# A change to a kernel

A Trainium2 kernel in raw Bass. Each change is traced through the code before it is run; then its result is given, and at the end why.

## The inputs

From the reference program:

~~~python
kernel_name = 'mk_adaln_ffn_d1_seqx_r4_1ecc4f'
~~~

The reference program's inputs, by name, type and shape:

~~~text
x: float32 [8, 256, 1024]
itok_B_2_6: int32 [8]
L0_cond_W_gate: float32 [2752, 1024]
L0_cond_W_up: float32 [2752, 1024]
L0_cond_W_down: float32 [1024, 2752]
L0_cond_A_gate: float32 [1, 16, 16, 1024]
L0_cond_B_gate: float32 [1, 16, 2752, 16]
L0_cond_A_up: float32 [1, 16, 16, 1024]
L0_cond_B_up: float32 [1, 16, 2752, 16]
L0_cond_A_down: float32 [1, 16, 16, 2752]
L0_cond_B_down: float32 [1, 16, 1024, 16]
L0_ffn_W_gate: float32 [1024, 8]
L0_ffn_b_gate: float32 [8]
L0_ffn_W_e: float32 [8, 1024, 1024]
L0_ffn_b_e: float32 [8, 1024]
~~~

## The kernel

This version passes the check below. Parts that the changes do not touch are left out, as marked.

~~~python
from contextlib import ExitStack
import concourse.bass as bass
from concourse import mybir
F32 = mybir.dt.float32
F32R = mybir.dt.float32r
BF16 = mybir.dt.bfloat16
I32 = mybir.dt.int32
U32 = mybir.dt.uint32
ALU = mybir.AluOpType
ACT = mybir.ActivationFunctionType
AX = mybir.AxisListType
T = 2048
H = 1024
F = 2752
NG = 4
NC = 22
NU = 65
S2 = 43
NE = 8
NB = 39
NBP = 40
RW = 3
XAT = [S2 + 4, S2 + 7, S2 + 10, S2 + 13]
EARLY = {(0, 0): S2 + 3, (0, 1): S2 + 5, (0, 2): S2 + 7, (0, 3): S2 + 9, (0, 4): S2 + 15, (0, 5): S2 + 16,
         (0, 6): S2 + 17, (0, 7): S2 + 18, (1, 0): S2 + 19, (1, 1): S2 + 20, (1, 2): S2 + 21}
class Jobs:
    def __init__(self):
        self.jobs = []
    def add(self, key, fn, *args):
        self.jobs.append((key, len(self.jobs), fn, args))
    def run(self, eng):
        for _, _, fn, args in sorted(self.jobs, key=lambda j: j[:2]):
            fn(eng, *args)
def unit_gate(g, c):
    return g * NU + 2 * c
def unit_up(g, c):
    return g * NU + (2 * c + 1 if c < NC - 1 else 2 * c)
def unit_down(g, h, j):
    return g * NU + S2 + 11 * h + j
def piece_list():
# ... lines 41 to 54 left out
def build(nc, xp, xn, wp, agu, bgu, bdn, itok, wgt, bg, we, be, cst_f, cst_i, ident_d, ut_d, out):
    pieces = piece_list()
    at = {p: i for i, p in enumerate(pieces)}
    LT = [(q, h, h) for q in range(12) for h in range(2)]
    LT += [(12 + t, 0, t % 2) for t in range(4)] + [(12 + t, 1, t % 2) for t in range(4)]
    LT_AT = {(q, h): m for m, (q, h, _) in enumerate(LT)}
    NP = len(pieces)
    ctx = ExitStack()
    with ctx:
        def sb(name, shape, dt):
            return ctx.enter_context(nc.sbuf_tensor(name, shape, dt))
        def sem(name):
            return ctx.enter_context(nc.semaphore(name))
        XO, AO = 0, 8192
        BO = AO + 21 * 1024 + 512
        LO = BO + 2 * 512
        LA = 38 * 32 + 96
        RN = LO + 2 * LA
        R = sb("R", [128, RN], F32R)
        ring = sb("ring", [128, RW * 2048], F32R)
        TT = sb("TT", [96, 3, 512], F32R)
# ... lines 76 to 78 left out
        ybuf = sb("ybuf", [128, 4, 1024], F32)
        sbuf2 = sb("sbuf2", [128, 4, 512], F32)
        ytp = sb("ytp", [128, 1024], F32)
        ident = sb("ident", [128, 128], F32)
        ut = sb("ut", [128, 256], BF16)
        cf = sb("cf", [128, 512], F32)
        ci = sb("ci", [128, 32], F32)
        wg_s = sb("wg_s", [128, 8, 8], F32)
        bg_s = sb("bg_s", [128, 8], F32)
        Lg = sb("Lg", [128, 16, 8], F32)
        mx = sb("mx", [128, 16, 8], F32)
        mi = sb("mi", [128, 16, 8], U32)
# ... lines 91 to 95 left out
        gidx = sb("gidx", [128, NBP], U32)
        sidx = sb("sidx", [128, NBP], U32)
        meta = sb("meta", [128, 128], I32)
        oE = sb("oE", [128, NBP], F32R)
        msk = sb("msk", [128, 16, 8], BF16)
        posi = sb("posi", [128, 3, 32], U32)
        PS = ctx.enter_context(nc.psum_tensor("PS", [128, 8, 512], F32))
        def x_t(part, k):
            return R[:, XO + part * 4096 + k * 512: XO + part * 4096 + (k + 1) * 512]
        def act_t(c, part):
            o = AO + c * 1024 + part * 512
            return R[:, o:o + 512]
        def b_t(slot):
            return R[0:96, BO + slot * 512: BO + (slot + 1) * 512]
        def a_t(b):
            return R[:, LO + b * LA: LO + (b + 1) * LA]
        def ring_t(n, part):
            o = (n % RW) * 2048 + part * 1024
            return ring[:, o:o + 1024]
        def s_w_t(e, k, part):
            o = (e % 2) * 16384 + k * 2048 + part * 1024
            return R[:, o:o + 1024]
        s_c = sem("s_c")
        s_cb = sem("s_cb")
# ... lines 120 to 131 left out
        s_ya, s_yd = sem("s_ya"), sem("s_yd")
        s_yst = sem("s_yst")
        s_lt, s_lc, s_lg, s_L = sem("s_lt"), sem("s_lc"), sem("s_lg"), sem("s_L")
        s_x0 = sem("s_x0")
        s_v = sem("s_v")
        s_m = sem("s_m")
        s_rk = sem("s_rk")
        s_oh, s_pm, s_meta = sem("s_oh"), sem("s_pm"), sem("s_meta")
        s_b0, s_bd, s_bias = sem("s_b0"), sem("s_bd"), sem("s_bias")
        s_gd = [sem(f"s_gd{i}") for i in range(3)]
        s_tp, s_tc, s_tlo = sem("s_tp"), sem("s_tc"), sem("s_tlo")
        s_blk, s_zr, s_sc = sem("s_blk"), sem("s_zr"), sem("s_sc")
        y_d = nc.dram_tensor("y_scratch", (T, H), F32).ap()
        tok1 = cf[:, 0:16]
        io8 = cf[:, 16:24]
        io40 = cf[:, 24:64]
        thr = cf[:, 64:80]
        tri = cf[:, 80:144]
        io128 = cf[:, 144:272]
        dump = cf[:, 272:273]
        ecol = cf[:, 273:274]
        pcol = cf[:, 274:275]
        cB = ci[:, 0:22]
        cD = ci[:, 22:24]
        block = ctx.enter_context(nc.Block())
        @block.sync
        def _(sp):
            def load(i):
                kind, a, b = pieces[i]
                if i >= RW:
                    sp.wait_ge(s_lo, i - RW + 1)
                if kind == "x":
                    src = xp[a * 4 + b]
                elif kind == "w":
                    src = wp[b]
                else:
                    src = we[a, b]
                sp.dma_start(raw[:, i % RW, :], src).then_inc(s_raw[i % RW], 16)
            load(0)
            load(1)
            sp.dma_start(lorai[:, :], itok.partition_broadcast(128)).then_inc(s_c, 16)
            sp.dma_start(ci[:, :], cst_i).then_inc(s_c, 16)
            load(2)
            for dst, src in ((ident[:, :], ident_d), (ut[:, :], ut_d), (cf[:, :], cst_f), (wg_s[:, :, :], wgt),
                             (bg_s[:, :], bg.partition_broadcast(128))):
                sp.dma_start(dst, src).then_inc(s_cb, 16)
            for i in range(RW, len(pieces)):
                load(i)
        pool = Jobs()
        def ioa(ap):
            return bass.IndirectOffsetOnAxis(ap=ap, axis=0)
        def gather_a(e, g):
            if g == 0:
                e.wait_ge(s_idx, 3)
            else:
                e.wait_ge(s_ll, 2 * g)
            for b in range(2):
                e.indirect_dma_start(out=araw[:, b, :], out_offset=None, in_=agu,
                                     in_offset=ioa(idx_a[:, 2 * g + b:2 * g + b + 1])).then_inc(s_ar, 16)
        def gather_b(e, g, i):
            n = g * 26 + i
            if n >= 2:
                e.wait_ge(s_bl, n - 1)
            if i < NC:
                for b in range(2):
                    e.indirect_dma_start(out=braw[:, n % 2, b * 256:(b + 1) * 256], out_offset=None, in_=bgu,
                                         in_offset=ioa(idx_b[0:96, 2 * g + b, i:i + 1])).then_inc(s_braw[n % 2], 16)
            else:
                h, b = divmod(i - NC, 2)
                e.indirect_dma_start(out=braw[:, n % 2, :], out_offset=None, in_=bdn,
                                     in_offset=ioa(idx_d[0:96, 2 * g + b, h:h + 1])).then_inc(s_braw[n % 2], 16)
        def braw_value(n):
            return 16 * sum(2 if m % 26 < NC else 1 for m in range(n % 2, n + 1, 2))
        def b_use(g, i):
            if i < NC:
                return unit_up(g, i)
            return unit_down(g, (i - NC) // 2, 10)
        def store_y(e, g):
            e.wait_ge(s_ya, 4 * (g + 1))
            e.wait_ge(s_yd, 4 * (g + 1))
            e.dma_start(y_d[g * 512:(g + 1) * 512, :].rearrange("(t p) n -> p t n", p=128),
                        ybuf[:, :, :]).then_inc(s_yst, 16)
        def copy_x(e, g):
            e.dma_start(out[g * 512:(g + 1) * 512, :], xn[g * 512:(g + 1) * 512, :]).then_inc(s_x0, 16)
            if g == 0:
                e.dma_start(out[T:T + 128, :], xn[0:128, :]).then_inc(s_x0, 16)
        for g in range(NG):
            pool.add(g * NU - 30, gather_a, g)
            for i in range(26):
                n = g * 26 + i
                p2 = n - 2
                pool.add(b_use(p2 // 26, p2 % 26) - 6 if n >= 2 else -20, gather_b, g, i)
            pool.add(g * NU + 10, lambda e, g=g: (e.wait_ge(s_pe, g * NU + 6), copy_x(e, g)))
            pool.add(g * NU + NU - 0.5, store_y, g)
        def gather_y(e, b):
            if b == 0:
                e.wait_ge(s_yst, 16 * NG)
                e.wait_ge(s_pm, 2)
                e.wait_ge(s_x0, 16 * (NG + 1))
                e.wait_ge(s_lt, 32)
            if b >= 3:
                e.wait_ge(s_tp, b - 2)
            e.indirect_dma_start(out=ybuf[:, b % 3, :], out_offset=None, in_=y_d,
                                 in_offset=ioa(gidx[:, b:b + 1])).then_inc(s_gd[b % 3], 16)
        def y_lo(e, b):
            e.wait_ge(s_tc, b + 1)
            e.tensor_tensor(ring_t(b % 2, 1), ytp[:, :], ring_t(b % 2, 0), ALU.subtract).then_inc(s_tlo, 1)
        def scatter(e, b):
            e.wait_ge(s_zr, b + 1)
            if b:
                e.wait_ge(s_sc, 16 * b)
            e.indirect_dma_start(out=out, out_offset=ioa(sidx[:, b:b + 1]),
                                 in_=sbuf2[:, 2 * (b % 2):2 * (b % 2) + 2, :].rearrange("p a n -> p (a n)"),
                                 in_offset=None, compute_op=ALU.add).then_inc(s_sc, 16)
        act = Jobs()
        dve = Jobs()
        def arrived(e, i):
            e.wait_ge(s_raw[i % RW], 16 * (i // RW + 1))
        def piece_dst(i, part):
            kind, a, b = pieces[i]
            if kind == "x":
                o = XO + part * 4096 + b * 1024
                return R[:, o:o + 1024]
            if kind == "e":
                return s_w_t(a, b, part)
            return ring_t(a * NU + b, part)
        def early_after(e, k):
            j = 8 * e + k - 4
            return unit_down(NG - 1, 1, j) if j >= 0 else unit_up(NG - 1, NC - 1)
        def split_hi(e, i):
# ... lines 262 to 269 left out
            elif a > 0:
                e.wait_ge(s_pe, (a - 1) * NU + S2)
            e.activation(piece_dst(i, 0), raw[:, i % RW, :], ACT.Copy).then_inc(s_hi, 1)
        def split_lo(e, i):
            e.wait_ge(s_hi, i + 1)
            e.tensor_tensor(piece_dst(i, 1), raw[:, i % RW, :], piece_dst(i, 0), ALU.subtract).then_inc(s_lo, 1)
        for i, (kind, a, b) in enumerate(pieces):
            if kind == "w":
# ... lines 278 to 285 left out
            dve.add(key + 0.55, split_lo, i)
        def grp(ap, off):
            return ap[:, 0:38 * 32].rearrange("p (q m) -> p q m", m=32)[:, :, off:off + 16]
        def a_hi(e, g):
            e.wait_ge(s_ar, 32 * (g + 1))
            e.wait_ge(s_init, 1)
            if g:
                e.wait_ge(s_pe, unit_down(g - 1, 0, 1) + 1)
            for b in range(2):
                e.activation(grp(a_t(b), 0), araw[:, b, :].rearrange("p (q m) -> p q m", m=16),
                             ACT.Copy).then_inc(s_lh, 1)
        def a_lo(e, g):
            for b in range(2):
                e.wait_ge(s_lh, 2 * g + b + 1)
                e.tensor_tensor(grp(a_t(b), 16), araw[:, b, :].rearrange("p (q m) -> p q m", m=16),
                                grp(a_t(b), 0), ALU.subtract).then_inc(s_ll, 1)
        def b_hi(e, n):
            e.wait_ge(s_braw[n % 2], braw_value(n))
            if n >= 2:
                e.wait_ge(s_pe, b_use((n - 2) // 26, (n - 2) % 26) + 1)
            e.activation(b_t(n % 2), braw[:, n % 2, :], ACT.Copy).then_inc(s_bh, 1)
        def b_lo(e, n):
            e.wait_ge(s_bh, n + 1)
            m = b_t(n % 2)[32:64, :]
            e.tensor_tensor(m, braw[32:64, n % 2, :], m, ALU.subtract).then_inc(s_bl, 1)
        def t_hi(e, g):
            e.wait_ge(s_t, 2 * g + 1)
            for q in range(2):
                for r in range(2):
                    e.activation(TT[32 * r:32 * r + 32, q, :], PS[32 * q:32 * q + 32, 2, :], ACT.Copy,
                                 scale=0.5).then_inc(s_th, 1)
        def t_lo(e, g):
            e.wait_ge(s_th, 6 * g + 4)
            for q in range(2):
                e.scalar_tensor_tensor(out=TT[64:96, q, :], in0=PS[32 * q:32 * q + 32, 2, :], scalar=0.5,
                                       in1=TT[0:32, q, :], op0=ALU.mult, op1=ALU.subtract).then_inc(s_tl, 1)
        def td_hi(e, g):
            e.wait_ge(s_t, 2 * g + 2)
            for r in range(2):
                e.activation(TT[32 * r:32 * r + 32, 2, :], PS[0:32, 4, :], ACT.Copy, scale=0.5).then_inc(s_th, 1)
        def td_lo(e, g):
            e.wait_ge(s_th, 6 * g + 6)
            e.scalar_tensor_tensor(out=TT[64:96, 2, :], in0=PS[0:32, 4, :], scalar=0.5, in1=TT[0:32, 2, :],
                                   op0=ALU.mult, op1=ALU.subtract).then_inc(s_tl, 1)
        def silu(e, g, c):
            n = g * NC + c
# ... lines 332 to 341 left out
        def gated(e, g, c):
# ... lines 343 to 346 left out
            if c < NC - 1:
                e.wait_ge(s_pe, unit_up(g, c) + 1)
                e.tensor_tensor(sbuf2[:, 2 + c % 2, :], sbuf2[:, c % 2, :], PS[:, 2 * (c % 2) + 1, :],
                                ALU.mult).then_inc(s_a, 1)
            else:
                e.wait_ge(s_u21, g + 1)
                e.tensor_tensor(sbuf2[0:64, 2 + c % 2, :], sbuf2[0:64, c % 2, :], sbuf2[0:64, 2, :],
                                ALU.mult).then_inc(s_a, 1)
        def act_hi(e, g, c):
            n = g * NC + c
            e.wait_ge(s_a, n + 1)
            p = 128 if c < NC - 1 else 64
            e.activation(act_t(c, 0)[0:p, :], sbuf2[0:p, 2 + c % 2, :], ACT.Copy).then_inc(s_ah, 1)
        def act_lo(e, g, c):
            n = g * NC + c
            e.wait_ge(s_ah, n + 1)
            if c < NC - 1:
                dst, p = act_t(c, 1), 128
            else:
                dst, p = act_t(c, 0)[64:128, :], 64
            e.tensor_tensor(dst, sbuf2[0:p, 2 + c % 2, :], act_t(c, 0)[0:p, :], ALU.subtract).then_inc(s_act, 1)
        def y_out(e, g, h, tt, s):
            if tt < 3:
                e.wait_ge(s_z, g * 6 + h * 3 + tt + 1)
            else:
                e.wait_ge(s_pe, unit_down(g, h, 10) + 1)
            if g and h == 0:
                e.wait_ge(s_yst, 16 * g)
                e.wait_ge(s_lt, 8 * g)
            dst = ybuf[:, tt, h * 512:(h + 1) * 512]
            if s is s_ya:
                e.activation(dst, PS[:, 4 * h + tt, :], ACT.Copy).then_inc(s, 1)
            else:
                e.tensor_copy(dst, PS[:, 4 * h + tt, :]).then_inc(s, 1)
        def lt_banks(q):
            return ((5, 6), 7) if q < 12 else ((0, 1), 2 + q % 4 // 2)
        def lt_copy(e, m):
            q, h, slot = LT[m]
            e.wait_ge(s_lt, m + 1)
            if m >= 2:
                e.wait_ge(s_lg, m - 1)
            e.activation(ytp[:, slot * 512:(slot + 1) * 512], PS[:, lt_banks(q)[0][slot], :], ACT.Copy).then_inc(s_lc, 1)
        def l_add(e, q):
            e.wait_ge(s_lg, LT_AT[q if q < 12 else q | 1, 1] + 1)
            if q == 0:
                e.wait_ge(s_cb, 80)
            col = 8 * (q % 4)
            e.tensor_tensor(Lg[:, q, :], PS[:, lt_banks(q)[1], col:col + 8], bg_s[:, :], ALU.add).then_inc(s_L, 1)
            e.wait_ge(s_L, 3 * q + 1)
            e.max(mx[:, q, :], Lg[:, q, :]).then_inc(s_L, 1)
            e.wait_ge(s_L, 3 * q + 2)
            e.max_index(mi[:, q, :], mx[:, q, :], Lg[:, q, :]).then_inc(s_L, 1)
        for g in range(NG):
            a_key = -4.0 if g == 0 else unit_down(g - 1, 0, 3)
            act.add(a_key, a_hi, g)
            dve.add(a_key, a_lo, g)
# ... lines 403 to 419 left out
            for tt in range(4):
                q = 4 * g + tt
                if g < NG - 1:
                    for h in range(2):
                        act.add(unit_gate(g + 1, tt + 1) + 0.06, lt_copy, LT_AT[q, h])
                    dve.add(unit_up(g + 1, tt + 1) + 0.06, l_add, q)
                else:
                    act.add(unit_down(g, 1, tt + 1) + 0.06, lt_copy, LT_AT[q, 0])
                    act.add(unit_down(g, 1, 10) + 0.2, lt_copy, LT_AT[q, 1])
                    dve.add(unit_down(g, 1, 10) + 0.3, l_add, q)
        bias_raw = araw[:, :, :].rearrange("p b n -> p (b n)")[:, 0:1024]
        bias = R[:, 32768:33792]
        def load_bias(e):
            e.wait_ge(s_ll, 2 * NG)
            e.memset(bias_raw, 0.0).then_inc(s_b0, 1)
            e.wait_ge(s_b0, 1)
            e.dma_start(bias_raw[0:8, :], be).then_inc(s_bd, 16)
            e.dma_start(bias_raw[32:40, :], be).then_inc(s_bd, 16)
        def bias_hi(e):
            e.wait_ge(s_bd, 32)
            e.wait_ge(s_pe, NG * NU)
            e.activation(bias, bias_raw, ACT.Copy).then_inc(s_bias, 1)
        def bias_lo(e):
            e.wait_ge(s_bias, 1)
            e.tensor_tensor(bias[32:64, :], bias_raw[32:64, :], bias[32:64, :], ALU.subtract).then_inc(s_bias, 1)
        pool.add(NG * NU - 8, load_bias)
        act.add(NG * NU + 30, bias_hi)
        dve.add(NG * NU + 30, bias_lo)
        def blk_hi(e, b):
            e.wait_ge(s_tp, b + 1)
            if b >= 2:
                e.wait_ge(s_blk, b)
            if b == 0:
                e.wait_ge(s_pm, 2)
                e.wait_ge(s_meta, 1)
            tp = PS[:, 2 * (b % 2):2 * (b % 2) + 2, :].rearrange("p a n -> p (a n)")
            if b:
                e.wait_ge(s_tlo, b)
            e.activation(ytp[:, :], tp, ACT.Copy)
            e.activation(ring_t(b % 2, 0), tp, ACT.Copy).then_inc(s_tc, 1)
        def blk_out(e, b):
            e.wait_ge(s_blk, b + 2)
            if b >= 2:
                e.wait_ge(s_sc, 16 * (b - 1))
            z = PS[:, 4 + 2 * (b % 2):6 + 2 * (b % 2), :]
            e.activation(sbuf2[:, 2 * (b % 2):2 * (b % 2) + 2, :], z, ACT.Relu, scale=0.5).then_inc(s_zr, 1)
        @block.gpsimd
        def _(e):
            e.memset(R[:, LO:RN].bitcast(F32), 0.0).then_inc(s_init, 1)
            pool.run(e)
            for b in range(3):
                gather_y(e, b)
            y_lo(e, 0)
            for b in range(NB):
                if b + 1 < NB:
                    y_lo(e, b + 1)
                if b + 3 < NB:
                    gather_y(e, b + 3)
                scatter(e, b)
            e.wait_ge(s_sc, 16 * NB)
        @block.scalar
        def _(e):
            act.run(e)
            for b in range(NB):
                blk_hi(e, b)
                if b:
                    blk_out(e, b - 1)
            blk_out(e, NB - 1)
        RT = ytp
        OB = ring[:, 0:32 * NBP].rearrange("p (q b) -> p q b", b=NBP)
        OR = ring[:, 32 * NBP:32 * NBP + 4096].rearrange("p (q r) -> p q r", r=128)
        @block.vector
        def _(e):
            n = [0]
            def link(ins):
                n[0] += 1
                ins.then_inc(s_v, 1)
                e.wait_ge(s_v, n[0])
# ... lines 498 to 505 left out
            e.scalar_tensor_tensor(out=idx_d[:, :, :], in0=l3.to_broadcast([128, 8, 2]), scalar=32.0,
                                   in1=cD.rearrange("p (o c) -> p o c", o=1).to_broadcast([128, 8, 2]),
                                   op0=ALU.mult, op1=ALU.add).then_inc(s_idx, 3)
            dve.run(e)
            def bc(ap, shape):
                return ap.to_broadcast(shape)
            idf = RT[:, 0:32].rearrange("p (t s) -> p t s", s=2)
            oh = [RT[:, 32 + 128 * s:160 + 128 * s].rearrange("p (t e) -> p t e", e=8) for s in range(2)]
            e.wait_ge(s_L, 48)
            link(e.tensor_copy(idf, mi[:, :, 0:2]))
            for s in range(2):
                link(e.tensor_tensor(oh[s], bc(io8.rearrange("p (o e) -> p o e", o=1), [128, 16, 8]),
                                     bc(idf[:, :, s:s + 1], [128, 16, 8]), ALU.is_equal))
            e.tensor_tensor(msk[:, :, :], oh[0], oh[1], ALU.add).then_inc(s_m, 1)
            e.wait_ge(s_rk, 1)
            rk = PS[:, 0, 0:136].rearrange("p (t e) -> p t e", e=8)
            cmp1 = RT[:, 288:416].rearrange("p (e j) -> p e j", j=16)
            cmp2 = RT[:, 288:352].rearrange("p (e j) -> p e j", j=8)
            nb, cb, base, ne = (RT[:, 416 + 8 * i:424 + 8 * i] for i in range(4))
            link(e.tensor_copy(ne, rk[:, 16, :]))
            link(e.tensor_tensor(cmp1, bc(ne.rearrange("p (e o) -> p e o", o=1), [128, 8, 16]),
                                 bc(thr.rearrange("p (o j) -> p o j", o=1), [128, 8, 16]), ALU.is_gt))
            link(e.tensor_reduce(nb, cmp1, AX.X, ALU.add))
            link(e.tensor_tensor(cmp2, bc(nb.rearrange("p (o j) -> p o j", o=1), [128, 8, 8]),
                                 tri.rearrange("p (e j) -> p e j", j=8), ALU.mult))
            link(e.tensor_reduce(cb, cmp2, AX.X, ALU.add))
            link(e.tensor_tensor(base, cb, nb, ALU.subtract))
            R2 = RT[:, 448:576].rearrange("p (t e) -> p t e", e=8)
            link(e.scalar_tensor_tensor(out=R2, in0=bc(base.rearrange("p (o e) -> p o e", o=1), [128, 16, 8]),
                                        scalar=128.0, in1=rk[:, 0:16, :], op0=ALU.mult, op1=ALU.add))
            pos = RT[:, 576:608].rearrange("p (t s) -> p t s", s=2)
            for s in range(2):
                link(e.tensor_tensor(oh[s], oh[s], R2, ALU.mult))
                link(e.tensor_reduce(pos[:, :, s], oh[s], AX.X, ALU.add))
            link(e.tensor_copy(posi[:, 0, :], RT[:, 576:608]))
            link(e.tensor_scalar(posi[:, 1, :], posi[:, 0, :], 7, None, ALU.logical_shift_right))
            link(e.tensor_scalar(posi[:, 2, :], posi[:, 0, :], 127, None, ALU.bitwise_and))
            blkf, rf = RT[:, 608:640], RT[:, 640:672]
            link(e.tensor_copy(blkf, posi[:, 1, :]))
            link(e.tensor_copy(rf, posi[:, 2, :]))
            link(e.tensor_tensor(OB, bc(io40.rearrange("p (o b) -> p o b", o=1), [128, 32, NBP]),
                                 bc(blkf.rearrange("p (q o) -> p q o", o=1), [128, 32, NBP]), ALU.is_equal))
            OB4 = OB.rearrange("p (t s) b -> p t (s b)", s=2)
            link(e.tensor_tensor(OB4, OB4, bc(tok1.rearrange("p (t o) -> p t o", o=1), [128, 16, 2 * NBP]), ALU.mult))
            for i in range(4):
                e.tensor_tensor(OR[:, 8 * i:8 * i + 8, :], bc(io128.rearrange("p (o r) -> p o r", o=1), [128, 8, 128]),
                                bc(rf[:, 8 * i:8 * i + 8].rearrange("p (q o) -> p q o", o=1), [128, 8, 128]),
                                ALU.is_equal).then_inc(s_oh, 1)
            eb = RT[:, 672:712]
            cm2 = RT[:, 0:320].rearrange("p (b e) -> p b e", e=8)
            link(e.tensor_tensor(cm2, bc(io40.rearrange("p (b o) -> p b o", o=1), [128, NBP, 8]),
                                 bc(cb.rearrange("p (o e) -> p o e", o=1), [128, NBP, 8]), ALU.is_ge))
            link(e.tensor_reduce(eb, cm2, AX.X, ALU.add))
# ... lines 559 to 562 left out
            link(e.tensor_scalar(meta[:, 120:128], cb, 1.0, None, ALU.add))
            e.tensor_tensor(oE[:, :], eb, ecol.to_broadcast([128, NBP]), ALU.is_equal).then_inc(s_meta, 1)
            e.wait_ge(s_rk, 2)
            pm1, isz = RT[:, 712:752], RT[:, 752:792]
            PM = PS[:, 1, 0:NBP]
            link(e.tensor_scalar(pm1, PM, -1.0, None, ALU.add))
            link(e.tensor_scalar(isz, PM, 0.0, dump, ALU.is_equal, ALU.mult))
            e.tensor_scalar(gidx[:, :], pm1, 0.0, None, ALU.max).then_inc(s_pm, 1)
            e.tensor_tensor(sidx[:, :], pm1, isz, ALU.add).then_inc(s_pm, 1)
            for ex in range(1, NE):
                if ex >= 2:
                    e.wait_ge(s_blk, e.value_load(meta[0:1, 118 + ex:119 + ex], min_val=1, max_val=NB + 1))
                for k in range(8):
                    if (ex, k) in EARLY:
# ... lines 577 to 579 left out
                    link(e.tensor_copy(s_w_t(ex, k, 0), raw[:, i % RW, :]))
                    e.tensor_tensor(s_w_t(ex, k, 1), raw[:, i % RW, :], s_w_t(ex, k, 0), ALU.subtract).then_inc(s_lo, 1)
        @block.tensor
        def _(e):
            def mm3(out_, hi, lo, whi, wlo, start, stop=False):
                e.matmul(out_, hi, whi, start=start, stop=False)
                e.matmul(out_, hi, wlo, start=False, stop=False)
                return e.matmul(out_, lo, whi, start=False, stop=stop)
            def lora_in(g):
                e.wait_ge(s_ll, 2 * g + 2)
                for b in range(2):
                    for k in range(8):
                        for part in range(2):
                            m = e.matmul(PS[:, 2, b * 256:(b + 1) * 256], a_t(b)[:, k * 64:k * 64 + 128],
                                         x_t(part, k)[:, b * 256:(b + 1) * 256], start=(k == 0 and part == 0),
                                         stop=(k == 7 and part == 1))
                m.then_inc(s_t, 1)
            def lora_out(g, c, bank, q, last):
                n = g * 26 + c
                e.wait_ge(s_bl, n + 1)
                e.wait_ge(s_tl, 3 * g + 2)
                for b in range(2):
                    o = b * 256 + q * 128
                    m = e.matmul(PS[:, bank, b * 256:(b + 1) * 256], b_t(n % 2)[:, o:o + 128],
                                 TT[:, q, b * 256:(b + 1) * 256], start=False, stop=last and b == 1)
                return m
            def first(g, c, q):
# ... lines 607 to 617 left out
                if c == 0 and g:
                    e.wait_ge(s_ya, 4 * g - 2)
                    e.wait_ge(s_yd, 4 * g - 2)
                w = [ring_t(n, 0), ring_t(n, 1)]
                for k in range(8):
# ... lines 623 to 628 left out
                if c == NC - 1:
                    lora_out(g, c, bank, 0, False)
                    lora_out(g, c, bank, 1, True).then_inc(s_pe, 1)
                elif c == 0:
                    if q == 0:
                        lora_in(g)
                    else:
                        lora_out(g, 0, 0, 0, True).then_inc(s_pe, 1)
                        lora_out(g, 0, 1, 1, True).then_inc(s_pe, 1)
                else:
                    lora_out(g, c, bank, q, True).then_inc(s_pe, 1)
            def lora_down_in(g, c):
                e.wait_ge(s_act, g * NC + c + 1)
                if c == 0 and g:
                    e.wait_ge(s_ya, 4 * g)
                for part in range(2 if c < NC - 1 else 1):
                    for b in range(2):
# ... lines 646 to 651 left out
            def down(g, h, j):
                n = unit_down(g, h, j)
                e.wait_ge(s_lo, at[("w", g, n - g * NU)] + 1)
                e.wait_ge(s_act, g * NC + 2 * j + 2 if h == 0 else g * NC + NC)
                if j == 0 and h == 0:
                    e.wait_ge(s_a, g * NC + NC - 1)
                    e.wait_ge(s_u21, g + 1)
                if j == 0 and h == 1:
                    e.wait_ge(s_tl, 3 * g + 3)
                    if g:
                        e.wait_ge(s_lc, 8 * g)
                        e.wait_ge(s_L, 12 * g)
                w = [ring_t(n, 0), ring_t(n, 1)]
                def part(tt, cc):
                    c = 2 * j + cc
                    o = PS[:, 4 * h + tt, :]
                    ts = slice(tt * 128, (tt + 1) * 128)
                    whi, wlo = (x[:, cc * 512:(cc + 1) * 512] for x in w)
                    if c < NC - 1:
                        return mm3(o, act_t(c, 0)[:, ts], act_t(c, 1)[:, ts], whi, wlo, start=(c == 0))
                    e.matmul(o, act_t(c, 0)[:, ts], whi, start=False, stop=False)
                    return e.matmul(o, act_t(c, 0)[:, ts], wlo, start=False, stop=False)
# ... lines 674 to 681 left out
                for tt in range(4):
# ... lines 683 to 690 left out
                    e.matmul(PS[:, 4 * h + tt, :], TT[:, 2, tt * 128:(tt + 1) * 128], b_t(nb_ % 2),
                             start=False, stop=True).then_inc(s_z if tt < 3 else s_pe, 1)
            def logit_turn(m):
                q, h, slot = LT[m]
                g, tt = q // 4, q % 4
                if m == 0:
                    e.wait_ge(s_cb, 80)
                if m >= 2:
                    e.wait_ge(s_lc, m - 1)
                if g < NG - 1:
                    e.wait_ge(s_ya, 4 * (g + 1))
                    e.wait_ge(s_yd, 4 * (g + 1))
                else:
                    e.wait_ge(s_yd if tt % 2 else s_ya, 4 * g + 2 * h + tt // 2 + 1)
                for k in range(4):
                    i = e.transpose(PS[:, lt_banks(q)[0][slot], k * 128:(k + 1) * 128],
                                    ybuf[:, tt, h * 512 + k * 128:h * 512 + (k + 1) * 128], ident[:, :])
                i.then_inc(s_lt, 1)
            def logit_sum(m):
                q, h, slot = LT[m]
                e.wait_ge(s_lc, m + 1)
                if q and h == 0 and q <= 12:
                    e.wait_ge(s_L, 3 * q - 2)
                col = 8 * (q % 4)
                for k in range(4):
                    i = e.matmul(PS[:, lt_banks(q)[1], col:col + 8],
                                 ytp[:, slot * 512 + k * 128:slot * 512 + (k + 1) * 128], wg_s[:, 4 * h + k, :],
                                 start=(k == 0 and h == 0 and (q < 12 or q % 2 == 0)), stop=(k == 3 and h == 1),
                                 skip_group_check=True)
                i.then_inc(s_lg, 1)
            for g in range(NG):
                for c in range(NC):
                    first(g, c, 0)
# ... lines 724 to 746 left out
            logit_turn(last[3])
            logit_sum(last[2])
            logit_sum(last[3])
            e.wait_ge(s_m, 1)
            rk = PS[:, 0, 0:136].rearrange("p (t e) -> p t e", e=8)
            for t in range(16):
                n_ = 16 - t
                e.matmul(rk[:, t + 1:17, :], ut[:, 128:256],
                         msk[:, t:t + 1, :].to_broadcast([128, n_, 8]), start=(t == 0), stop=False,
                         skip_group_check=True)
            e.matmul(rk[:, 0:16, :], ut[:, 0:128], msk[:, :, :], start=False, stop=True,
                     skip_group_check=True).then_inc(s_rk, 1)
            for q in range(32):
                if q % 8 == 0:
                    e.wait_ge(s_oh, q // 8 + 1)
                m = e.matmul(PS[:, 1, 0:NBP], OR[:, q, :], OB[:, q, :], start=(q == 0), stop=(q == 31))
            m.then_inc(s_rk, 1)
            def turn(b):
                e.wait_ge(s_gd[b % 3], 16 * (b // 3 + 1))
                if b >= 2:
                    e.wait_ge(s_tc, b - 1)
                for k in range(8):
                    m = e.transpose(PS[:, 2 * (b % 2) + k // 4, (k % 4) * 128:(k % 4 + 1) * 128],
                                    ybuf[:, b % 3, k * 128:(k + 1) * 128], ident[:, :])
                    if b == 0 and k == 0:
                        m.then_inc(s_blk, 1)
                m.then_inc(s_tp, 1)
            e.wait_ge(s_meta, 1)
            turn(0)
            e.wait_ge(s_bias, 2)
            for b in range(NB):
                if b + 1 < NB:
                    turn(b + 1)
                side = e.value_load(meta[0:1, b:b + 1], min_val=0, max_val=1)
                ready = e.value_load(meta[0:1, NBP + b:NBP + b + 1], min_val=NP - 56, max_val=NP)
                off = e.snap(side * 16384)
                e.wait_ge(s_tc, b + 1)
                e.wait_ge(s_tlo, b + 1)
                e.wait_ge(s_lo, ready)
                if b >= 2:
                    e.wait_ge(s_zr, b - 1)
                for k in range(8):
                    ks = slice(k * 128, (k + 1) * 128)
                    hi, lo = ring_t(b % 2, 0)[:, ks], ring_t(b % 2, 1)[:, ks]
                    for n in range(2):
                        o = PS[:, 4 + 2 * (b % 2) + n, :]
                        w = [R[:, bass.ds(off + (k * 2048 + p * 1024 + n * 512), 512)] for p in range(2)]
                        mm3(o, hi, lo, w[0], w[1], start=(k == 0))
                for n in range(2):
                    m = e.matmul(PS[:, 4 + 2 * (b % 2) + n, :], oE[:, b:b + 1].to_broadcast([128, 128]),
                                 bias[:, n * 512:(n + 1) * 512], start=False, stop=True)
                m.then_inc(s_blk, 1)
def tables():
    import numpy as np
    p = np.arange(128)
    cf = np.zeros((128, 512), np.float32)
    cf[:, 0:16] = 128 * np.arange(16)[None] + p[:, None] + 1
    cf[:, 16:24] = np.arange(8)
    cf[:, 24:64] = np.arange(40)
    cf[:, 64:80] = 128 * np.arange(16)
    cf[:, 80:144] = (np.arange(8)[None, :] <= np.arange(8)[:, None]).reshape(-1)
    cf[:, 144:272] = np.arange(128)
    cf[:, 272] = 2049 + p
    cf[:, 273] = np.where(p < 8, p, np.where((p >= 32) & (p < 40), p - 32, -1))
    ci = np.zeros((128, 32), np.float32)
    ci[:, 0:22] = ((p % 16) * 22)[:, None] + np.arange(22)
    ci[:, 22:24] = ((p % 16) * 2)[:, None] + np.arange(2)
    ci[:, 24] = p
    ut = np.concatenate([(p[:, None] < p[None, :]), np.ones((128, 128), bool)], 1)
    return cf, ci, np.eye(128, dtype=np.float32), ut
def kernel(**inputs):
# ... lines 818 to 822 left out
    A = {k: np.asarray(v) for k, v in inputs.items()}
    x = A["x"].reshape(T, H)
    xp = x.reshape(4, 512, 4, 2, 128).transpose(0, 2, 4, 3, 1).reshape(16, 128, 1024)
    def first(w):
        n = w.shape[0] // 128
        return w.reshape(n, 128, 8, 128).transpose(0, 3, 2, 1).reshape(n, 128, 1024)
# ... lines 829 to 848 left out
    cf, ci, ident, ut = tables()
# ... lines 850 to 856 left out
    args = [nc.dram_tensor(f"in_{k}", v.shape, mb.dt.from_np(v.dtype), kind="ExternalInput").ap()
            for k, v in arrays.items()]
    out = nc.dram_tensor("out_0", (T + 128, H), mb.dt.float32, kind="ExternalOutput").ap()
# ... lines 860 to 863 left out
~~~

## The check

Each version is built for the chip and then run in the instruction-level simulator with its race detector on. The run must end, and the outputs must be finite and agree with the reference within bounds. A version can fail by a data race, a semaphore race, a deadlock, NaN or inf, wrong values, a read of memory that it has not written, or a refusal by the build. The simulator fills memory that was never written with NaN and refuses most reads of bytes that still belong to an earlier tile.

## Change 1, to the kernel above

~~~diff
--- before.py
+++ after.py
@@ -81,7 +81,7 @@
         ytp = sb("ytp", [128, 1024], F32)
         ident = sb("ident", [128, 128], F32)
         ut = sb("ut", [128, 256], BF16)
-        cf = sb("cf", [128, 512], F32)
+        cf = sb("cf", [128, 352], F32)
         ci = sb("ci", [128, 32], F32)
         wg_s = sb("wg_s", [128, 8, 8], F32)
         bg_s = sb("bg_s", [128, 8], F32)
@@ -98,6 +98,7 @@
         meta = sb("meta", [128, 128], I32)
         oE = sb("oE", [128, NBP], F32R)
         msk = sb("msk", [128, 16, 8], BF16)
+        rf = sb("rf", [128, 32], F32)
         posi = sb("posi", [128, 3, 32], U32)
         PS = ctx.enter_context(nc.psum_tensor("PS", [128, 8, 512], F32))
         def x_t(part, k):
@@ -146,11 +147,10 @@
         io8 = cf[:, 16:24]
         io40 = cf[:, 24:64]
         thr = cf[:, 64:80]
-        tri = cf[:, 80:144]
-        io128 = cf[:, 144:272]
-        dump = cf[:, 272:273]
-        ecol = cf[:, 273:274]
-        pcol = cf[:, 274:275]
+        tri = cf[:, 80:208]
+        io128 = cf[:, 208:336]
+        dump = cf[:, 336:337]
+        ecol = cf[:, 337:338]
         cB = ci[:, 0:22]
         cD = ci[:, 22:24]
         block = ctx.enter_context(nc.Block())
@@ -206,11 +206,12 @@
             if i < NC:
                 return unit_up(g, i)
             return unit_down(g, (i - NC) // 2, 10)
-        def store_y(e, g):
-            e.wait_ge(s_ya, 4 * (g + 1))
-            e.wait_ge(s_yd, 4 * (g + 1))
-            e.dma_start(y_d[g * 512:(g + 1) * 512, :].rearrange("(t p) n -> p t n", p=128),
-                        ybuf[:, :, :]).then_inc(s_yst, 16)
+        def store_y(e, g, h, t0, t1):
+            e.wait_ge(s_ya, 4 * g + 2 * h + (t1 + 1) // 2)
+            e.wait_ge(s_yd, 4 * g + 2 * h + t1 // 2)
+            cols = slice(h * 512, (h + 1) * 512)
+            e.dma_start(y_d[g * 512 + t0 * 128:g * 512 + t1 * 128, cols].rearrange("(t p) n -> p t n", p=128),
+                        ybuf[:, t0:t1, cols]).then_inc(s_yst, 16)
         def copy_x(e, g):
             e.dma_start(out[g * 512:(g + 1) * 512, :], xn[g * 512:(g + 1) * 512, :]).then_inc(s_x0, 16)
             if g == 0:
@@ -222,10 +223,15 @@
                 p2 = n - 2
                 pool.add(b_use(p2 // 26, p2 % 26) - 6 if n >= 2 else -20, gather_b, g, i)
             pool.add(g * NU + 10, lambda e, g=g: (e.wait_ge(s_pe, g * NU + 6), copy_x(e, g)))
-            pool.add(g * NU + NU - 0.5, store_y, g)
+            pool.add(g * NU + NU - 11, store_y, g, 0, 0, 4)
+            if g < NG - 1:
+                pool.add(g * NU + NU - 0.5, store_y, g, 1, 0, 4)
+            else:
+                for t in range(4):
+                    pool.add(g * NU + NU - 0.5, store_y, g, 1, t, t + 1)
         def gather_y(e, b):
             if b == 0:
-                e.wait_ge(s_yst, 16 * NG)
+                e.wait_ge(s_yst, 16 * (2 * NG + 3))
                 e.wait_ge(s_pm, 2)
                 e.wait_ge(s_x0, 16 * (NG + 1))
                 e.wait_ge(s_lt, 32)
@@ -371,7 +377,7 @@
             else:
                 e.wait_ge(s_pe, unit_down(g, h, 10) + 1)
             if g and h == 0:
-                e.wait_ge(s_yst, 16 * g)
+                e.wait_ge(s_yst, 32 * g)
                 e.wait_ge(s_lt, 8 * g)
             dst = ybuf[:, tt, h * 512:(h + 1) * 512]
             if s is s_ya:
@@ -387,15 +393,23 @@
                 e.wait_ge(s_lg, m - 1)
             e.activation(ytp[:, slot * 512:(slot + 1) * 512], PS[:, lt_banks(q)[0][slot], :], ACT.Copy).then_inc(s_lc, 1)
         def l_add(e, q):
-            e.wait_ge(s_lg, LT_AT[q if q < 12 else q | 1, 1] + 1)
+            e.wait_ge(s_lg, LT_AT[q + 1, 1] + 1)
             if q == 0:
                 e.wait_ge(s_cb, 80)
             col = 8 * (q % 4)
-            e.tensor_tensor(Lg[:, q, :], PS[:, lt_banks(q)[1], col:col + 8], bg_s[:, :], ALU.add).then_inc(s_L, 1)
-            e.wait_ge(s_L, 3 * q + 1)
-            e.max(mx[:, q, :], Lg[:, q, :]).then_inc(s_L, 1)
-            e.wait_ge(s_L, 3 * q + 2)
-            e.max_index(mi[:, q, :], mx[:, q, :], Lg[:, q, :]).then_inc(s_L, 1)
+            n = 3 * (q // 2)
+            e.tensor_tensor(Lg[:, q:q + 2, :],
+                            PS[:, lt_banks(q)[1], col:col + 16].rearrange("p (a b) -> p a b", b=8),
+                            bg_s[:, :].rearrange("p (o b) -> p o b", o=1).to_broadcast([128, 2, 8]),
+                            ALU.add).then_inc(s_L, 1)
+            e.wait_ge(s_L, n + 1)
+            for t in range(2):
+                m = e.max(mx[:, q + t, :], Lg[:, q + t, :])
+            m.then_inc(s_L, 1)
+            e.wait_ge(s_L, n + 2)
+            for t in range(2):
+                m = e.max_index(mi[:, q + t, :], mx[:, q + t, :], Lg[:, q + t, :])
+            m.then_inc(s_L, 1)
         for g in range(NG):
             a_key = -4.0 if g == 0 else unit_down(g - 1, 0, 3)
             act.add(a_key, a_hi, g)
@@ -422,11 +436,13 @@
                 if g < NG - 1:
                     for h in range(2):
                         act.add(unit_gate(g + 1, tt + 1) + 0.06, lt_copy, LT_AT[q, h])
-                    dve.add(unit_up(g + 1, tt + 1) + 0.06, l_add, q)
+                    if tt % 2:
+                        dve.add(unit_up(g + 1, tt + 1) + 0.06, l_add, q - 1)
                 else:
                     act.add(unit_down(g, 1, tt + 1) + 0.06, lt_copy, LT_AT[q, 0])
                     act.add(unit_down(g, 1, 10) + 0.2, lt_copy, LT_AT[q, 1])
-                    dve.add(unit_down(g, 1, 10) + 0.3, l_add, q)
+                    if tt % 2:
+                        dve.add(unit_down(g, 1, 10) + 0.3, l_add, q - 1)
         bias_raw = araw[:, :, :].rearrange("p b n -> p (b n)")[:, 0:1024]
         bias = R[:, 32768:33792]
         def load_bias(e):
@@ -486,8 +502,8 @@
                     blk_out(e, b - 1)
             blk_out(e, NB - 1)
         RT = ytp
-        OB = ring[:, 0:32 * NBP].rearrange("p (q b) -> p q b", b=NBP)
-        OR = ring[:, 32 * NBP:32 * NBP + 4096].rearrange("p (q r) -> p q r", r=128)
+        OB = ring[:, 0:1280].rearrange("p (q b) -> p q b", b=NBP)
+        OR = ring[:, 1280:1280 + 4096].rearrange("p (q r) -> p q r", r=128)
         @block.vector
         def _(e):
             n = [0]
@@ -509,48 +525,42 @@
             dve.run(e)
             def bc(ap, shape):
                 return ap.to_broadcast(shape)
-            idf = RT[:, 0:32].rearrange("p (t s) -> p t s", s=2)
-            oh = [RT[:, 32 + 128 * s:160 + 128 * s].rearrange("p (t e) -> p t e", e=8) for s in range(2)]
-            e.wait_ge(s_L, 48)
-            link(e.tensor_copy(idf, mi[:, :, 0:2]))
-            for s in range(2):
-                link(e.tensor_tensor(oh[s], bc(io8.rearrange("p (o e) -> p o e", o=1), [128, 16, 8]),
-                                     bc(idf[:, :, s:s + 1], [128, 16, 8]), ALU.is_equal))
-            e.tensor_tensor(msk[:, :, :], oh[0], oh[1], ALU.add).then_inc(s_m, 1)
+            ids = mi[:, :, 0:2].rearrange("p t (s o) -> p s t o", o=1)
+            oh = RT[:, 0:256].rearrange("p (s t e) -> p s t e", s=2, e=8)
+            e.wait_ge(s_L, 24)
+            link(e.tensor_tensor(oh, bc(io8.rearrange("p (a b e) -> p a b e", a=1, b=1), [128, 2, 16, 8]),
+                                 bc(ids, [128, 2, 16, 8]), ALU.is_equal))
+            e.tensor_tensor(msk[:, :, :], oh[:, 0], oh[:, 1], ALU.add).then_inc(s_m, 1)
             e.wait_ge(s_rk, 1)
             rk = PS[:, 0, 0:136].rearrange("p (t e) -> p t e", e=8)
-            cmp1 = RT[:, 288:416].rearrange("p (e j) -> p e j", j=16)
-            cmp2 = RT[:, 288:352].rearrange("p (e j) -> p e j", j=8)
-            nb, cb, base, ne = (RT[:, 416 + 8 * i:424 + 8 * i] for i in range(4))
-            link(e.tensor_copy(ne, rk[:, 16, :]))
-            link(e.tensor_tensor(cmp1, bc(ne.rearrange("p (e o) -> p e o", o=1), [128, 8, 16]),
+            cmp1 = RT[:, 256:384].rearrange("p (e j) -> p e j", j=16)
+            cmp2 = RT[:, 256:384].rearrange("p (e j) -> p e j", j=8)
+            nb = RT[:, 384:392]
+            cb, cbx = RT[:, 392:400], RT[:, 400:408]
+            link(e.tensor_tensor(cmp1, bc(rk[:, 16, :].rearrange("p (e o) -> p e o", o=1), [128, 8, 16]),
                                  bc(thr.rearrange("p (o j) -> p o j", o=1), [128, 8, 16]), ALU.is_gt))
             link(e.tensor_reduce(nb, cmp1, AX.X, ALU.add))
-            link(e.tensor_tensor(cmp2, bc(nb.rearrange("p (o j) -> p o j", o=1), [128, 8, 8]),
+            link(e.tensor_tensor(cmp2, bc(nb.rearrange("p (o j) -> p o j", o=1), [128, 16, 8]),
                                  tri.rearrange("p (e j) -> p e j", j=8), ALU.mult))
-            link(e.tensor_reduce(cb, cmp2, AX.X, ALU.add))
-            link(e.tensor_tensor(base, cb, nb, ALU.subtract))
-            R2 = RT[:, 448:576].rearrange("p (t e) -> p t e", e=8)
-            link(e.scalar_tensor_tensor(out=R2, in0=bc(base.rearrange("p (o e) -> p o e", o=1), [128, 16, 8]),
+            link(e.tensor_reduce(RT[:, 392:408], cmp2, AX.X, ALU.add))
+            R2 = RT[:, 408:536].rearrange("p (t e) -> p t e", e=8)
+            link(e.scalar_tensor_tensor(out=R2, in0=bc(cbx.rearrange("p (o e) -> p o e", o=1), [128, 16, 8]),
                                         scalar=128.0, in1=rk[:, 0:16, :], op0=ALU.mult, op1=ALU.add))
-            pos = RT[:, 576:608].rearrange("p (t s) -> p t s", s=2)
-            for s in range(2):
-                link(e.tensor_tensor(oh[s], oh[s], R2, ALU.mult))
-                link(e.tensor_reduce(pos[:, :, s], oh[s], AX.X, ALU.add))
-            link(e.tensor_copy(posi[:, 0, :], RT[:, 576:608]))
-            link(e.tensor_scalar(posi[:, 1, :], posi[:, 0, :], 7, None, ALU.logical_shift_right))
+            link(e.tensor_tensor(oh, oh, bc(R2.rearrange("p (o t) e -> p o t e", o=1), [128, 2, 16, 8]), ALU.mult))
+            with nc.allow_low_precision(reason="whole numbers under 2^13"):
+                link(e.tensor_reduce(posi[:, 0, :].rearrange("p (s t) -> p s t", s=2), oh, AX.X, ALU.add))
+            e.tensor_scalar(posi[:, 1, :], posi[:, 0, :], 7, None, ALU.logical_shift_right)
             link(e.tensor_scalar(posi[:, 2, :], posi[:, 0, :], 127, None, ALU.bitwise_and))
-            blkf, rf = RT[:, 608:640], RT[:, 640:672]
-            link(e.tensor_copy(blkf, posi[:, 1, :]))
-            link(e.tensor_copy(rf, posi[:, 2, :]))
+            link(e.tensor_copy(rf[:, :], posi[:, 2, :]))
             link(e.tensor_tensor(OB, bc(io40.rearrange("p (o b) -> p o b", o=1), [128, 32, NBP]),
-                                 bc(blkf.rearrange("p (q o) -> p q o", o=1), [128, 32, NBP]), ALU.is_equal))
-            OB4 = OB.rearrange("p (t s) b -> p t (s b)", s=2)
-            link(e.tensor_tensor(OB4, OB4, bc(tok1.rearrange("p (t o) -> p t o", o=1), [128, 16, 2 * NBP]), ALU.mult))
-            for i in range(4):
-                e.tensor_tensor(OR[:, 8 * i:8 * i + 8, :], bc(io128.rearrange("p (o r) -> p o r", o=1), [128, 8, 128]),
-                                bc(rf[:, 8 * i:8 * i + 8].rearrange("p (q o) -> p q o", o=1), [128, 8, 128]),
-                                ALU.is_equal).then_inc(s_oh, 1)
+                                 bc(posi[:, 1, :].rearrange("p (q o) -> p q o", o=1), [128, 32, NBP]), ALU.is_equal))
+            OB4 = OB.rearrange("p (s t) b -> p s t b", s=2)
+            e.tensor_tensor(OB4, OB4, bc(tok1.rearrange("p (a t b) -> p a t b", a=1, b=1), [128, 2, 16, NBP]),
+                            ALU.mult).then_inc(s_oh, 1)
+            for q in range(32):
+                m = e.tensor_scalar(OR[:, q, :], io128, rf[:, q:q + 1], None, ALU.is_equal)
+                if q % 4 == 3:
+                    m.then_inc(s_oh, 1)
             eb = RT[:, 672:712]
             cm2 = RT[:, 0:320].rearrange("p (b e) -> p b e", e=8)
             link(e.tensor_tensor(cm2, bc(io40.rearrange("p (b o) -> p b o", o=1), [128, NBP, 8]),
@@ -565,9 +575,9 @@
             e.wait_ge(s_rk, 2)
             pm1, isz = RT[:, 712:752], RT[:, 752:792]
             PM = PS[:, 1, 0:NBP]
-            link(e.tensor_scalar(pm1, PM, -1.0, None, ALU.add))
+            e.tensor_scalar(gidx[:, :], PM, -1.0, 0.0, ALU.add, ALU.max).then_inc(s_pm, 1)
+            e.tensor_scalar(pm1, PM, -1.0, None, ALU.add)
             link(e.tensor_scalar(isz, PM, 0.0, dump, ALU.is_equal, ALU.mult))
-            e.tensor_scalar(gidx[:, :], pm1, 0.0, None, ALU.max).then_inc(s_pm, 1)
             e.tensor_tensor(sidx[:, :], pm1, isz, ALU.add).then_inc(s_pm, 1)
             for ex in range(1, NE):
                 if ex >= 2:
@@ -660,7 +670,7 @@
                     e.wait_ge(s_tl, 3 * g + 3)
                     if g:
                         e.wait_ge(s_lc, 8 * g)
-                        e.wait_ge(s_L, 12 * g)
+                        e.wait_ge(s_L, 6 * g)
                 w = [ring_t(n, 0), ring_t(n, 1)]
                 def part(tt, cc):
                     c = 2 * j + cc
@@ -709,13 +719,13 @@
             def logit_sum(m):
                 q, h, slot = LT[m]
                 e.wait_ge(s_lc, m + 1)
-                if q and h == 0 and q <= 12:
-                    e.wait_ge(s_L, 3 * q - 2)
+                if q and h == 0 and q <= 12 and q % 2 == 0:
+                    e.wait_ge(s_L, 3 * (q // 2))
                 col = 8 * (q % 4)
                 for k in range(4):
                     i = e.matmul(PS[:, lt_banks(q)[1], col:col + 8],
                                  ytp[:, slot * 512 + k * 128:slot * 512 + (k + 1) * 128], wg_s[:, 4 * h + k, :],
-                                 start=(k == 0 and h == 0 and (q < 12 or q % 2 == 0)), stop=(k == 3 and h == 1),
+                                 start=(k == 0 and h == 0 and q % 2 == 0), stop=(k == 3 and h == 1),
                                  skip_group_check=True)
                 i.then_inc(s_lg, 1)
             for g in range(NG):
@@ -747,6 +757,10 @@
             logit_turn(last[3])
             logit_sum(last[2])
             logit_sum(last[3])
+            def keep_warm(n):
+                for _ in range(n):
+                    e.matmul(PS[:, 5, 0:256], ut[:, 0:128], ut[:, :], start=True, stop=True)
+            keep_warm(15)
             e.wait_ge(s_m, 1)
             rk = PS[:, 0, 0:136].rearrange("p (t e) -> p t e", e=8)
             for t in range(16):
@@ -756,9 +770,10 @@
                          skip_group_check=True)
             e.matmul(rk[:, 0:16, :], ut[:, 0:128], msk[:, :, :], start=False, stop=True,
                      skip_group_check=True).then_inc(s_rk, 1)
+            keep_warm(30)
             for q in range(32):
-                if q % 8 == 0:
-                    e.wait_ge(s_oh, q // 8 + 1)
+                if q % 4 == 0:
+                    e.wait_ge(s_oh, q // 4 + 2)
                 m = e.matmul(PS[:, 1, 0:NBP], OR[:, q, :], OB[:, q, :], start=(q == 0), stop=(q == 31))
             m.then_inc(s_rk, 1)
             def turn(b):
@@ -772,11 +787,12 @@
                         m.then_inc(s_blk, 1)
                 m.then_inc(s_tp, 1)
             e.wait_ge(s_meta, 1)
+            used = e.value_load(meta[0:1, 127:128], min_val=1, max_val=NB + 1)
+            keep_warm(20)
             turn(0)
+            keep_warm(15)
             e.wait_ge(s_bias, 2)
             for b in range(NB):
-                if b + 1 < NB:
-                    turn(b + 1)
                 side = e.value_load(meta[0:1, b:b + 1], min_val=0, max_val=1)
                 ready = e.value_load(meta[0:1, NBP + b:NBP + b + 1], min_val=NP - 56, max_val=NP)
                 off = e.snap(side * 16384)
@@ -785,29 +801,46 @@
                 e.wait_ge(s_lo, ready)
                 if b >= 2:
                     e.wait_ge(s_zr, b - 1)
-                for k in range(8):
-                    ks = slice(k * 128, (k + 1) * 128)
-                    hi, lo = ring_t(b % 2, 0)[:, ks], ring_t(b % 2, 1)[:, ks]
+                def products(ks):
+                    for k in ks:
+                        kk = slice(k * 128, (k + 1) * 128)
+                        hi, lo = ring_t(b % 2, 0)[:, kk], ring_t(b % 2, 1)[:, kk]
+                        for n in range(2):
+                            o = PS[:, 4 + 2 * (b % 2) + n, :]
+                            w = [R[:, bass.ds(off + (k * 2048 + p * 1024 + n * 512), 512)] for p in range(2)]
+                            mm3(o, hi, lo, w[0], w[1], start=(k == 0))
+                def add_bias(start):
                     for n in range(2):
-                        o = PS[:, 4 + 2 * (b % 2) + n, :]
-                        w = [R[:, bass.ds(off + (k * 2048 + p * 1024 + n * 512), 512)] for p in range(2)]
-                        mm3(o, hi, lo, w[0], w[1], start=(k == 0))
-                for n in range(2):
-                    m = e.matmul(PS[:, 4 + 2 * (b % 2) + n, :], oE[:, b:b + 1].to_broadcast([128, 128]),
-                                 bias[:, n * 512:(n + 1) * 512], start=False, stop=True)
-                m.then_inc(s_blk, 1)
+                        m = e.matmul(PS[:, 4 + 2 * (b % 2) + n, :], oE[:, b:b + 1].to_broadcast([128, 128]),
+                                     bias[:, n * 512:(n + 1) * 512], start=start, stop=True)
+                    m.then_inc(s_blk, 1)
+                if b < 32:
+                    products(range(4))
+                    turn(b + 1)
+                    products(range(4, 8))
+                    add_bias(False)
+                else:
+                    if b + 1 < NB:
+                        turn(b + 1)
+                    with e.If(used > b + 1):
+                        products(range(8))
+                        add_bias(False)
+                    with e.Else():
+                        add_bias(True)
 def tables():
     import numpy as np
     p = np.arange(128)
-    cf = np.zeros((128, 512), np.float32)
-    cf[:, 0:16] = 128 * np.arange(16)[None] + p[:, None] + 1
+    cf = np.zeros((128, 352), np.float32)
+    cf[:, 0:16] = 128 * np.arange(16) + p[:, None] + 1
     cf[:, 16:24] = np.arange(8)
     cf[:, 24:64] = np.arange(40)
     cf[:, 64:80] = 128 * np.arange(16)
-    cf[:, 80:144] = (np.arange(8)[None, :] <= np.arange(8)[:, None]).reshape(-1)
-    cf[:, 144:272] = np.arange(128)
-    cf[:, 272] = 2049 + p
-    cf[:, 273] = np.where(p < 8, p, np.where((p >= 32) & (p < 40), p - 32, -1))
+    e = np.arange(8)
+    cf[:, 80:144] = (e[None, :] <= e[:, None]).reshape(-1)
+    cf[:, 144:208] = (e[None, :] < e[:, None]).reshape(-1)
+    cf[:, 208:336] = np.arange(128)
+    cf[:, 336] = 2049 + p
+    cf[:, 337] = np.where(p < 8, p, np.where((p >= 32) & (p < 40), p - 32, -1))
     ci = np.zeros((128, 32), np.float32)
     ci[:, 0:22] = ((p % 16) * 22)[:, None] + np.arange(22)
     ci[:, 22:24] = ((p % 16) * 2)[:, None] + np.arange(2)
~~~

### Trace

1. The hunks, in order.
- `cf` shrinks to 352 columns; `rf` [128,32] F32 is new; the `cf` views `tri`, `io128`, `dump`, `ecol` move and `pcol` goes.
- `store_y` is split by half and, in group 3, by row tile; the `s_yst` thresholds change.
- `l_add` handles two tiles: `s_L`, PSUM banks 7, 2, 3, `Lg`, `mx`, `mi`.
- The routing code on the Vector engine is shortened: `RT`, `posi`, `OB`, `OR`, `s_oh`, `gidx`, `s_pm`.
- Tensor engine: `s_L` waits, the `start` flag in `logit_sum`, `keep_warm` into bank 5, `s_oh` waits, `used`, `turn(b + 1)` moved, an `If`/`Else` from b = 32.
- `tables` follows the new columns.

2. Constants. `tri = cf[:, 80:208]` is 128 columns, read as 16 x 8. `tables` fills 80:144 with `<=` and 144:208 with `<`. `io128` at 208:336, `dump` at 336 and `ecol` at 337 match. `OB = ring[:, 0:1280]` equals 32*40, as before. SBUF shrinks by 640 bytes and grows by 128 per partition. `pcol` has no printed reader, and column 274 was zero before.

3. `s_yst` count. Groups 0 to 2 give two stores each and group 3 gives 1 + 4, so 11 stores; `16 * (2 * NG + 3)` is 176 = 16*11. `y_out` of group g waits for `32 * g`. Could a store of group g fill that count early? Its wait needs `s_ya >= 4 * g + 2`, which needs `y_out` of g itself. So exactly 2g stores can have contributed, and the full total is what the DMA completion rule asks for.

4. Data of each store. Even tiles raise `s_ya`, odd tiles `s_yd`, as `logit_turn` also assumes. For g=3, h=1, t=0: `s_ya >= 15`, `s_yd >= 14`. For t=1: 15 and 15. For t=3: 16 and 16. Each covers its tile. The `y_out` registrations are left out.

5. Does the earlier store block the GpSimd queue? Key g*65+54 sits before the next gathers at key g*65+58 (use unit g*65+64, less 6). It waits for the h=0 outputs, which follow unit g*65+53. The gathers for that unit's B slots have keys at or below g*65+47 and are issued already. `load_bias` at 252 follows key 249. No cycle.

6. `l_add` counts. Eight pairs give 24 increments, matching `wait_ge(s_L, 24)`; `6 * g` in `down` is two pairs per group. `logit_sum` for q=2 waits for 3, for q=12 for 18: the preceding pair has left bank 7. The pair's job keeps the old key of its odd tile, so the increment needed by q=2 comes no later in queue order than the old one. Part of the Tensor loop that places these turns is left out.

7. Written-bits in bank 7. At q=0 `start` clears the whole bank. q=1 has no start, finds columns 8:16 clear, overwrites and then accumulates. q=2 starts again after the pair was read. In the last group banks 2 and 3 start at q=12 and q=14, as before. Does a Tensor write meet the Vector read? `l_add(0)` waits for `LT_AT[1, 1] + 1`, and q=2 waits for `s_L`. Both sides are closed.

8. Two `max` instructions share one increment, on the second. The Trainium skill's PSUM page calls the VectorE queue strict FIFO, but its VectorE page warns that a same-engine read-after-write needs a semaphore. Here the wait on the second completion stands before `max_index`, and an instruction also intervenes for the first. The pattern holds for `posi[:, 1, :]` followed by the linked `posi[:, 2, :]`, and for `pm1` followed by the linked `isz`.

9. Routing arithmetic. `ids` is [128,2,16,1] U32, widened to [128,2,16,8]; three free dimensions fit, and the VectorE converts integer inputs. `cmp1` has one PSUM input, `rk[:, 16, :]`; `R2` also has one. `cb` at 392:400 is the inclusive sum, `cbx` at 400:408 the exclusive one, equal to the old `base`. `R2` occupies 408:536. `cm2` later covers 0:320 and spares `cb`. The hidden four lines before `meta[:, 120:128]` could use scratch columns, which cannot be judged.

10. Order of the 32 slots is now q = 16*s + t everywhere: the reduce output, `OB4` as `(s t)` with `tok1` over t, and `rf[:, q:q + 1]`. The sum over q does not mind the order. The reduce writes U32 inside `allow_low_precision`, with values below 2^13, so nothing is lost.

11. `s_oh` reaches 1 + 8 = 9. The product waits for q//4 + 2: 2 at q=0, meaning `OB` and four `OR` slices; 5 at q=12; 9 at q=28. `OB4` is unlinked, but its reader is the Tensor engine behind that wait. `rf` is linked before its first scalar read.

12. `gidx` is max(PM-1, 0), raised first; `sidx` raises `s_pm` to 2 after `isz` is linked. `turn(0)` overwrites banks 0 and 1, but only behind `s_gd[0]`, whose gather waits for `s_pm` 2. All PM and rk reads precede that.

13. `keep_warm` writes bank 5. Could the Vector engine still read tile 1 of group 3, h=1, there? `logit_turn` for q=13, h=1 waits `s_yd >= 15`, which that copy raises, and it precedes `keep_warm(15)`. `ut` arrived with `s_cb >= 80`. Later block 0 starts bank 5 afresh on the same engine.

14. `turn(b + 1)` moved into the products. At b=0, `turn(0)` is done, so `blk_hi(0)` and `y_lo(0)` can run; products, `turn(1)`, products follow. At b=5 the product needs `s_tc` 6 and `s_tlo` 6, and `turn(5)` came in trip 4. `blk_out(4)` follows `blk_hi(5)` and needs only finished work. `scatter(3)` needs `blk_out(3)`, which needs block 3. `turn(6)` waits for `s_tc` 5. At b=38 no turn is issued. Could `s_lo >= ready` now starve a turn? The weight copies wait for earlier experts' blocks only. No cycle.

15. The branch. `meta[127]` is cb[7] + 1, so `used > b + 1` means b < total. The total is at least 4096/128 = 32, so b < 32 is always used, and at most 39, so 40 is within bounds. `Else` starts both banks with the `oE` column: finite values go to the dump rows. Both arms raise `s_blk` once. All semaphore waits of the block are outside. `wait_ge(s_meta, 1)` stands before the load of `used`.

16. Weighing. No counted threshold, bank or table column disagrees. The riskiest new accesses are bank 5 under `keep_warm`, closed by the `s_yd` wait in `logit_turn`, and the branch on the long-held `used`, closed by the matching increments in both arms. What remains is the builder's view of the branch and the hidden scratch use. The forecast is a pass.

Verdict before the run: it passes the check (chance of passing: 77 in 100).

### Result

The version passed the check.

## Why change 1 passed

A near version was refused by the build:

~~~text
ValueError: Not accumulating in float32! This might be a precision bug. Fix or silence `with nc.allow_low_precision(reason=...):`
  line 896, in kernel: build(nc, *args, out)
  line 509, in build: @block.vector
  line 553, in _: link(e.tensor_reduce(posi[:, 0, :].rearrange("p (s t) -> p s t", s=2), oh, AX.X, ALU.add))
~~~

From that version to this one (the hunks that bear on the fault; 13 others are left out):

~~~diff
--- before.py
+++ after.py
@@ -551,20 +548,18 @@
                                         scalar=128.0, in1=rk[:, 0:16, :], op0=ALU.mult, op1=ALU.add))
             link(e.tensor_tensor(oh, oh, bc(R2.rearrange("p (o t) e -> p o t e", o=1), [128, 2, 16, 8]), ALU.mult))
-            link(e.tensor_reduce(posi[:, 0, :].rearrange("p (s t) -> p s t", s=2), oh, AX.X, ALU.add))
+            with nc.allow_low_precision(reason="whole numbers under 2^13"):
+                link(e.tensor_reduce(posi[:, 0, :].rearrange("p (s t) -> p s t", s=2), oh, AX.X, ALU.add))
             e.tensor_scalar(posi[:, 1, :], posi[:, 0, :], 7, None, ALU.logical_shift_right)
             link(e.tensor_scalar(posi[:, 2, :], posi[:, 0, :], 127, None, ALU.bitwise_and))
-            link(e.tensor_copy(rf, posi[:, 2, :]))
-            for i in range(4):
-                for q in range(8 * i, 8 * i + 8):
-                    m = e.tensor_scalar(OR[:, q, :], io128b[:, :], rf[:, q:q + 1], None, ALU.is_equal)
-                m.then_inc(s_oh, 1)
-                if i == 0:
-                    link(e.tensor_tensor(OB, bc(io40.rearrange("p (o b) -> p o b", o=1), [128, 32, NBP]),
-                                         bc(posi[:, 1, :].rearrange("p (q o) -> p q o", o=1), [128, 32, NBP]),
-                                         ALU.is_equal))
-                    e.tensor_scalar(OBp, OB, pcol1, None, ALU.mult)
-                    e.tensor_tensor(OBt.rearrange("p (s t) b -> p s t b", s=2), OB.rearrange("p (s t) b -> p s t b", s=2),
-                                    bc(tok0.rearrange("p (a t b) -> p a t b", a=1, b=1), [128, 2, 16, NBP]),
-                                    ALU.mult).then_inc(s_oh, 1)
+            link(e.tensor_copy(rf[:, :], posi[:, 2, :]))
+            link(e.tensor_tensor(OB, bc(io40.rearrange("p (o b) -> p o b", o=1), [128, 32, NBP]),
+                                 bc(posi[:, 1, :].rearrange("p (q o) -> p q o", o=1), [128, 32, NBP]), ALU.is_equal))
+            OB4 = OB.rearrange("p (s t) b -> p s t b", s=2)
+            e.tensor_tensor(OB4, OB4, bc(tok1.rearrange("p (a t b) -> p a t b", a=1, b=1), [128, 2, 16, NBP]),
+                            ALU.mult).then_inc(s_oh, 1)
+            for q in range(32):
+                m = e.tensor_scalar(OR[:, q, :], io128, rf[:, q:q + 1], None, ALU.is_equal)
+                if q % 4 == 3:
+                    m.then_inc(s_oh, 1)
             eb = RT[:, 672:712]
             cm2 = RT[:, 0:320].rearrange("p (b e) -> p b e", e=8)
~~~

The place most likely to break at the build is the reduce that now writes an integer tensor directly. In the earlier passing kernel `tensor_reduce` wrote `pos`, a float32 view of `RT`, and a separate `tensor_copy` converted it into `posi[:, 0, :]`. The change drops that copy and lets the reduce write `posi`, declared `[128, 3, 32], U32`.

The near version had the same reduce without a wrapper. The builder stopped at exactly that line with "Not accumulating in float32!". The passing version puts it inside `with nc.allow_low_precision(reason="whole numbers under 2^13")`. The deciding rule comes from the message: an add reduce whose output is not float32 needs this permission. Other edits separate the two versions, but the message names only this line.

The permission is sound here. After the mask product each sum over eight experts has at most one nonzero term, `cbx` times 128 plus a rank. With at most 39 blocks it is below 4992, so under 8192. The Trainium skill's VectorE page says compute is FP32 internally and integers are exact only below 2^24, so the value is exact before it is stored.

Whether the near version's other differences, such as its `io128b`, `OBp` and `OBt`, would have passed is not run.

On a chip. No chip run of this version is shown, and a pass in the simulator leaves that open.

The trace in hindsight. The forecast was right. Step 10 decided it: it saw that the reduce writes U32 "inside `allow_low_precision`, with values below 2^13". The bound recounts to 39 * 128 = 4992. The step gave the numeric ground but did not say that the build refuses the line without the wrapper.

One remark in step 6 is false but harmless: the old wait for q=2 was `s_L` 4, raised by the first instruction of the odd tile's job, while the new wait for 3 is raised by the last instruction of the pair's job, so it comes later within a job of the same key. Nothing in that job waits for the products of q=2, so no cycle follows. The 11 stores and 176 in step 3, `s_oh` up to 9 in step 11, and 24 for `s_L` in step 6 all recount. The pass settles the doubts of step 16 for the simulator: the builder accepts the branch, and the unprinted `meta` lines do no harm with their scratch columns. Steps 4, 6 and 9 named left-out lines and did not rest on them.

To carry over. When a conversion copy is removed so that an add `tensor_reduce` writes an integer tensor directly, check that the call stands inside `allow_low_precision` and that the largest sum is below 2^24.
